# A change to a kernel

A Trainium2 kernel in raw Bass. Each change is traced through the code before it is run; then its result is given, and at the end why.

## The inputs

From the reference program:

~~~python
kernel_name = 'mk_seq_postln_d1_jaxref_r8_ae1b4d'
_drawn_inputs = setup_inputs
def setup_inputs(seed: int=0):
    np.random.seed(seed)
    _w = jnp.asarray
    def _L0_attn_setup():
        import jax, jax.numpy as jnp
        import numpy as np
        D_MODEL = 256
        H = 16
        D_K = D_MODEL // H
        key = jax.random.key(seed)
        ks = jax.random.split(key, 9)
        b, n, d = (2, 256, D_MODEL)
        s = 1.0 / np.sqrt(d)
        return {'x': jax.random.normal(ks[0], (b, n, d), jnp.float32), 'Wq': jax.random.normal(ks[1], (d, d), jnp.float32) * s, 'bq': jax.random.normal(ks[2], (d,), jnp.float32) * 0.01, 'Wk': jax.random.normal(ks[3], (d, d), jnp.float32) * s, 'bk': jax.random.normal(ks[4], (d,), jnp.float32) * 0.01, 'Wv': jax.random.normal(ks[5], (d, d), jnp.float32) * s, 'bv': jax.random.normal(ks[6], (d,), jnp.float32) * 0.01, 'Wo': jax.random.normal(ks[7], (d, d), jnp.float32) * s, 'bo': jax.random.normal(ks[8], (d,), jnp.float32) * 0.01}
    _L0_attn_in = _L0_attn_setup()
    def _L0_ffn_setup():
        import jax, jax.numpy as jnp
        import numpy as np
        B, S, H = (1, 128, 256)
        F = 128
        E = 16
        K = 2
        NS = 1
        ROUTE_SCALE = 1.0
        key = jax.random.key(seed)
        ks = jax.random.split(key, 8)
        def w(k, shape, fan_in):
            return jax.random.normal(k, shape, jnp.float32) * fan_in ** (-0.5)
        return {'hidden_states': jax.random.normal(ks[0], (B, S, H), jnp.float32), 'gate_w': w(ks[1], (H, E), H), 'expert_bias': jnp.zeros((E,), jnp.float32), 'shared_gate_w': w(ks[2], (H, F * NS), H), 'shared_up_w': w(ks[3], (H, F * NS), H), 'shared_down_w': w(ks[4], (F * NS, H), F * NS), 'experts_gate_up': w(ks[5], (E, H, 2 * F), H), 'experts_down': w(ks[6], (E, F, H), F)}
    _L0_ffn_in = _L0_ffn_setup()
    _d = {'L0_attn_x': _L0_attn_in['x'], 'L0_attn_Wq': _L0_attn_in['Wq'], 'L0_attn_bq': _L0_attn_in['bq'], 'L0_attn_Wk': _L0_attn_in['Wk'], 'L0_attn_bk': _L0_attn_in['bk'], 'L0_attn_Wv': _L0_attn_in['Wv'], 'L0_attn_bv': _L0_attn_in['bv'], 'L0_attn_Wo': _L0_attn_in['Wo'], 'L0_attn_bo': _L0_attn_in['bo'], 'L0_ffn_gate_w': _L0_ffn_in['gate_w'], 'L0_ffn_expert_bias': _L0_ffn_in['expert_bias'], 'L0_ffn_shared_gate_w': _L0_ffn_in['shared_gate_w'], 'L0_ffn_shared_up_w': _L0_ffn_in['shared_up_w'], 'L0_ffn_shared_down_w': _L0_ffn_in['shared_down_w'], 'L0_ffn_experts_gate_up': _L0_ffn_in['experts_gate_up'], 'L0_ffn_experts_down': _L0_ffn_in['experts_down']}
    _x0 = _d['L0_attn_x']
    _d['L0_attn_x'] = jax.random.normal(jax.random.fold_in(jax.random.key(seed), 1), (4, 1024, 256), dtype=_x0.dtype)
    del _x0
    return _d
def setup_inputs(seed=0):
    import zlib
    import numpy as np
    out = dict(_drawn_inputs(seed))
    spreads = {'L0_ffn_expert_bias': (0.0, 0.1)}
    factors = {'L0_attn_bq': 8.0, 'L0_attn_bk': 8.0}
    for name, (base, spread) in spreads.items():
        noise = np.random.default_rng([zlib.crc32(name.encode()), seed]).standard_normal(out[name].shape)
        drawn = base * np.exp(spread * noise) if base else spread * noise
        out[name] = jnp.asarray(drawn.astype(out[name].dtype))
    for name, factor in factors.items():
        out[name] = (out[name] * factor).astype(out[name].dtype)
    return out
~~~

## The kernel

This version passes the check below. Parts that the changes do not touch are left out, as marked.

~~~python
from contextlib import ExitStack
import numpy as np
import concourse.bass as bass
from concourse import mybir
F32 = mybir.dt.float32
BF16 = mybir.dt.bfloat16
I32 = mybir.dt.int32
U32 = mybir.dt.uint32
ALU = mybir.AluOpType
ACT = mybir.ActivationFunctionType
AX = mybir.AxisListType
CONSTANTS = 6
P = 128
B, N, D = 4, 1024, 256
H, DK = 16, 16
DC = D // P
GH = 4
GROUPS = H // GH
GW = GH * DK
STEPS = B * GROUPS
CH = 512
HALVES = N // CH
CT = CH // P
NT = N // P
TILES = B * NT
E, F, TOPK = 16, 128, 2
# ... lines 27 to 43 left out
STACKS = 3
# ... lines 45 to 54 left out
    order, n, done, spent = [], 0, 0, 0
# ... lines 56 to 82 left out
def ring_before(item, first, last, second=False):
    at = RING_USERS.index(item) - len(RING)
    while at >= 0:
        if present(RING_USERS[at], first, last):
            return RING_USERS[at], 0
        at -= len(RING)
    if first:
# ... lines 90 to 102 left out
    per = len(EARLY) / (6 * EARLY_CHUNKS)
    return list(range(round(slot * per), round((slot + 1) * per)))
SECTIONS = 2
CHUNKS = B * HALVES
SEC_CHUNKS = CHUNKS // SECTIONS
SEC_TILES = TILES // SECTIONS
SEC_BLOCKS = SEC_TILES * TOPK + E
# ... lines 110 to 121 stand in the diff
    eng.wait_ge(sem, value)
def wait_apart(eng, sem, value, waited):
    eng.wait_ge(sem, value)
    eng.sem_inc(waited, 1)
def staggered(eng, stages, count, base=0, turns=None, until=None, beside=None):
    lag = max(b for b, _ in stages)
    def turn(t, k2, r):
        for behind, stage in stages:
            if isinstance(t, int) and not base <= t - behind < base + count:
                continue
            stage(t - behind, k2 + (r - behind) // 2, (r - behind) % 2)
    low, high = turns or (base, base + count + lag)
    start = max(base + lag + 2, low)
    start += start % 2
    end = min(base + count, high, until or high) // 2 * 2
    if start >= end:
        start = end = high
    for t in range(low, start):
        turn(t, t // 2, t % 2)
    if start < end:
        with eng.Fori(start // 2, end // 2) as j:
            turn(2 * j, j, 0)
            turn(2 * j + 1, j, 1)
    for t in range(end, high):
        turn(t, t // 2, t % 2)
        if beside is not None:
            beside(t)
def build(nc, x, xT, Wq, bq, Wk, bk, Wv, bv, Wo, bo, gate_w, expert_bias, sg_w, su_w, sd_w, gu_w, down_w, out):
    with ExitStack() as ctx:
        def sb(name, shape, dt):
            return ctx.enter_context(nc.sbuf_tensor(name, shape, dt))
        def sem(name):
            return ctx.enter_context(nc.semaphore(name))
        def dram(name, shape, dt):
            return nc.dram_tensor(name, shape, dt, kind="Internal").ap()
        qk_parts = dram("qk_parts", (2, 3, B * D, N), BF16)
        y_sorted = [dram(f"y_sorted{g}", (SEC_ROWS, ROW), F32) for g in range(SECTIONS)]
        z_back = dram("z_back", (TRASH + TRASHES * P, D), F32)
        ps = ctx.enter_context(nc.psum_tensor("ps", [P, 8, CH], F32))
        wqk = sb("wqk", [P, 2, DC, D], F32)
        wv = sb("wv", [P, DC, D], F32)
        wo = sb("wo", [P, DC, D], F32)
        bqk = sb("bqk", [P, 2, DC], F32)
        bv_all = sb("bv_all", [P, D], F32)
        bo_all = sb("bo_all", [P, D], F32)
        gate = sb("gate", [P, DC, E], F32)
        ebias = sb("ebias", [P, E], F32)
        wsg = sb("wsg", [P, DC, F], F32)
        wsu = sb("wsu", [P, DC, F], F32)
        wsd = sb("wsd", [P, D], F32)
        wgu = sb("wgu", [P, E, DC, 2 * F], F32)
        wdn = sb("wdn", [P, E, D], F32)
        ident = sb("ident", [P, P], F32)
        ident_b = sb("ident_b", [P, P], BF16)
        mask_b = sb("mask_b", [P, P], BF16)
        before_b = sb("before_b", [P, P], BF16)
        ones_b = sb("ones_b", [P, P], BF16)
        iota_e = sb("iota_e", [P, E], F32)
        iota_blk = sb("iota_blk", [P, SEC_BLOCKS], F32)
        minus_half = sb("minus_half", [P, CT], F32)
        v_home = sb("v_home", [P, TILES * ROW], F32)
        v_all = v_home[:, 0:STEPS * NT * GW].rearrange("p (a b c) -> p a b c", b=NT, c=GW)
        y_rows_all = v_home[:, :].rearrange("p (t d) -> p t d", d=ROW)
        y_all = y_rows_all[:, :, 0:D]
        y_ids = y_rows_all[:, :, D:ROW].bitcast(I32)
        a_all = sb("a_all", [P, STEPS, NT, GW], F32)
        sh_all = a_all[:, :, :, :].rearrange("p a b c -> p (a b c)").rearrange("p (t d) -> p t d", d=D)
# ... lines 189 to 195 stand in the diff
            if len(dims) == 2:
                v = v.rearrange("p (a b) -> p a b", b=dims[1])
            if len(dims) == 3:
                v = v.rearrange("p (a b c) -> p a b c", b=dims[1], c=dims[2])
            return v
# ... lines 201 to 208 left out
        third = wgu[:, :, :, :].rearrange("p e c n -> p (e c n)")[:, 0:2 * GH * N // 2].bitcast(BF16) \
            .rearrange("p (s h t) -> p s h t", s=2, h=GH)
        qs = [stacks[:, 0, 0], stacks[:, 1, 0], third[:, 0]]
        ks = [stacks[:, 0, 1], stacks[:, 1, 1], third[:, 1]]
        ones_ready = sem("ones_ready")
        vg_ready = sem("vg_ready")
        stack_loaded = [sem(f"stack_loaded{r}") for r in range(STACKS)]
        def load_stacks(sp, i, r):
            for n, (qp, kp) in enumerate(PRODUCTS):
                for s, (dst, part) in enumerate(((qs, qp), (ks, kp))):
                    sp.dma_start(dst[r][n * DK:(n + 1) * DK],
                                 qk_parts[s, part, bass.ds(i * GW, GW), :]
# ... lines 221 to 265 left out
        def copy_maxima(dve, i, qc, bank):
            dve.wait_ge(mT_ready[qc], i + 1)
            wait_count(dve, m_loaded[qc], 48 * i)
            dve.tensor_copy(mT[qc][:, :], ps[0:3 * GH, bank, :].bitcast(BF16)[:, 0:CH]).then_inc(mT_copied[qc], 1)
# ... lines 270 to 288 left out
        def load_max(sp, i, r, qc):
            sp.wait_ge(mT_copied[qc], i + 1)
            for part in range(3):
                sp.dma_start(qs[r][KS + part:KS + part + 1, :, qc * CH:(qc + 1) * CH],
                             mT[qc][part * GH:(part + 1) * GH, :]).then_inc(m_loaded[qc], 16)
        with ExitStack() as c1:
# ... lines 295 to 310 left out
            def _(sp):
                def load(c, b, half):
                    wait_count(sp, v_ready[1], c - 1)
                    sp.dma_start(xt[half], xT_v[:, :, bass.ds(c * CH, CH)]).then_inc(xt_loaded[half], 16)
                def store(c, b, half):
                    for t in range(4):
                        sp.wait_ge(lo_ready, c * 4 + t + 1)
                        sp.dma_start(
                            qk_parts[t // 2, :, bass.ds(b * D + (t % 2) * P, P), half * CH:(half + 1) * CH]
                            .rearrange("r p t -> p r t"), parts[t]).then_inc(stored[t], 16)
# ... lines 321 to 331 left out
            def _(pool):
# ... lines 333 to 337 left out
                pool.memset(minus_half[:, :], -0.5).then_inc(const_zeroed, 1)
# ... lines 339 to 353 left out
                def low(c, b, half):
# ... lines 355 to 363 left out
            def _(act):
                for i, (w, bias) in enumerate(((Wq, bq), (Wk, bk))):
                    act.dma_start(wqk[:, i], w.rearrange("(c p) n -> p c n", p=P)).then_inc(wqk_loaded[i], 16)
                    act.dma_start(bqk[:, i], bias).then_inc(bqk_loaded, 16)
# ... lines 368 to 378 left out
                def high(c, t):
                    act.wait_ge(proj_ready[t], c + 1)
                    wait_count(act, stored[t], 16 * c)
                    act.activation(parts[t][:, 0, :], ps[:, t, :], ACT.Identity,
                                   bias=bqk[:, t // 2, t % 2:t % 2 + 1]).then_inc(hi_ready, 1)
                def middle(c, t):
                    act.wait_ge(rest_ready[t], c + 1)
                    act.activation(parts[t][:, 1, :], rest[t], ACT.Copy).then_inc(mid_ready, 1)
# ... lines 387 to 430 left out
            def _(pe):
# ... lines 432 to 444 left out
                def project(c, b, half):
# ... lines 446 to 456 left out
                    for i in range(2):
# ... lines 458 to 460 left out
                        for j in range(2):
                            tt = 2 * i + j
                            for h in range(DC):
                                mm = pe.matmul(ps[:, 4 + i, j * D:(j + 1) * D],
# ... lines 465 to 467 left out
                        if isinstance(c, int):
                            early(c, 4 + i)
# ... lines 470 to 476 stand in the diff
            score_ready = sem("score_ready")
            exp_done = sem("exp_done")
# ... lines 479 to 486 left out
            def _(sp):
                def step(i, r, more=True, load=True):
                    load_max(sp, i, r, 1)
                    if more:
                        if load:
                            wait_count(sp, pv_done, NU * i)
                            load_stacks(sp, i + 2, (r + 2) % STACKS)
# ... lines 494 to 512 stand in the diff
                pool.memset(blank, 0.0).then_inc(blank_ready, 1)
                pool.wait_ge(blank_ready, 1)
                pool.iota(blank[:, :, D:ROW].bitcast(I32), [[P, TRASHES], [0, ROW - D]], base=TRASH,
                          channel_multiplier=1).then_inc(blank_ready, 1)
                def mask(i, u):
                    off = P * (UNITS[u][1] - CT * UNITS[u][0])
                    s = (u % PSLOTS) * GH
                    wait_apart(pool, exp_done, 2 * (NU * i + u) + 2, pool_waited)
                    blk_ = probs[:, s:s + GH, off:off + P]
                    pool.affine_select(out=blk_, in_=blk_, compare_op=ALU.is_ge, fill=0.0, base=0,
                                       pattern=[[0, GH], [1, P]], channel_multiplier=-1).then_inc(masked, 1)
                def step(i, r, more=True):
                    for u in DIAG[:CT]:
                        mask(i, u)
                    if more:
                        wait_count(pool, pv_done, NU * (i - 1))
                        values(pool, i + 1, (r + 1) % STACKS)
                    for u in DIAG[CT:]:
                        mask(i, u)
                for i in range(STACKS + 1):
                    step(i, i % STACKS)
                with pool.Fori(1, 4) as j:
                    for q in range(STACKS):
                        step(STACKS * j + q + 1, (q + 1) % STACKS)
                step(13, 13 % STACKS)
# ... lines 538 to 540 left out
            def _(act):
                def exp(i, u):
# ... lines 543 to 545 left out
                    for pair in range(2):
                        act.wait_ge(score_ready, 2 * (NU * i + u) + pair + 1)
                        act.activation(probs[:, s + 2 * pair:s + 2 * pair + 2, off:CH],
                                       ps[:, SCORE_BANK + 2 * pair:SCORE_BANK + 2 * pair + 2, off:CH],
                                       ACT.Exp, scale=float(DK) ** -0.5).then_inc(exp_done, 1)
                def copy_out(i, qc):
                    act.wait_ge(pv_done, NU * i + (CT if qc == 0 else NU))
                    wait_count(act, oT_ready, 2 * i + qc - 1)
                    act.activation(oT[qc][:, :], ps[:, OUT_BANK, :], ACT.Copy).then_inc(o_copied, 1)
                def step(i, prev=True):
                    for u in range(NU):
                        exp(i, u)
                        if u == 0 and prev:
                            copy_out(i - 1, 1)
                        if u == CT:
                            copy_out(i, 0)
# ... lines 562 to 567 left out
            def _(dve):
# ... lines 569 to 578 left out
                def step(i, first=False, last=False):
                    max_parts(dve, i, 1)
                    for item in ORDER:
                        what, n, _ = item
                        if item not in RING_USERS or not present(item, first, last):
                            continue
                        if what == "max":
                            piece_maximum(dve, i + 1, n, ring_bank(item))
                            if n == NM0 - 1:
                                max_parts(dve, i + 1, 0)
                        elif what == "turn_max":
                            copy_maxima(dve, i + 1 - n, n, ring_bank(item))
                        else:
                            normalise(i - n, n)
# ... lines 593 to 598 left out
            def _(pe):
# ... lines 600 to 640 left out
                def step(i, k3, r, first=False, last=False, second=False):
                    pe.wait_ge(vg_ready, i + 1)
                    for item in ORDER:
                        what, n, pair = item
                        if item == ("max", 0, 0) and not last:
                            pe.wait_ge(stack_loaded[(r + 1) % STACKS], 192 * (k3 + (r + 1) // STACKS) + 192)
                        if what == "scores":
                            scores(i, r, n, pair)
                        elif what == "weigh":
                            if n >= 0:
                                weigh(i, r, n)
                            elif not first:
                                weigh(i - 1, (r - 1) % STACKS, NU - 1)
                        elif present(item, first, last):
                            ring_free(i, item, first, last, second)
                            if what == "max":
                                piece_scores(pe, i + 1, (r + 1) % STACKS, n, ring_bank(item))
                            elif what == "turn_max":
                                turn_maxima(pe, i + 1 - n, n, ring_bank(item))
                            else:
                                turn_out(i - n, n)
# ... lines 662 to 671 stand in the diff
                turn_out(STEPS - 1, 1)
        held.close()
        scores_all = sb("scores_all", [P, TILES, E], F32)
        chosen = sb("chosen", [P, TOPK, TILES], F32)
        weight = sb("weight", [P, TOPK, TILES], F32)
        row_of = sb("row_of", [P, TOPK, TILES], U32)
        block_expert = sb("block_expert", [P, SECTIONS * SEC_BLOCKS], U32)
        with ExitStack() as c3:
            def small(name, shape, dt=F32):
                return c3.enter_context(nc.sbuf_tensor(name, shape, dt))
            attn = [piece(1024 * r, CT, D) for r in range(2)]
            attnT = [piece(2048 + 1024 * r, DC, CH) for r in range(2)]
            xr = [piece(4096 + 1024 * r, CT, D) for r in range(2)]
            res = [piece(6144 + 1024 * r, CT, D) for r in range(2)]
            yT = [small(f"yT{r}", [P, DC, CH]) for r in range(2)]
            stats = small("stats", [P, CT, 6])
            moments = [small(f"moments{r}", [P, CT, 2]) for r in range(2)]
            rstd = [small(f"rstd{r}", [P, CT]) for r in range(2)]
            enl = small("enl", [P, CT, E])
            biased = small("biased", [P, CT, E])
            top = small("top", [P, CT, 8])
            top_at = small("top_at", [P, CT, 8], U32)
            gact = [wqk[:, r, :, :].rearrange("p c n -> p (c n)") for r in range(2)]
            TE = SEC_TILES * E
# ... lines 696 to 698 left out
            pick = [by_tile(picks_at[:, TE * j:TE * (j + 1)]) for j in range(TOPK)]
            at = 2 * TE
            sorting = small("sorting", [P, at + SEC_BLOCKS + (2 * TOPK + 1) * SEC_TILES])
            run = [by_tile(sorting[:, TE * j:TE * (j + 1)]) for j in range(2)]
            over = piece(4096, SEC_BLOCKS, E)
            before_blk = sorting[:, at:at + SEC_BLOCKS]
            at += SEC_BLOCKS
            row_f, top_s = [sorting[:, at + k * TOPK * SEC_TILES:at + (k + 1) * TOPK * SEC_TILES]
                            .rearrange("p (j t) -> p j t", j=TOPK) for k in range(2)]
            at += 2 * TOPK * SEC_TILES
            sum_s = sorting[:, at:at + SEC_TILES]
            cnt = [bv_all[:, E * j:E * (j + 1)] for j in range(8)]
            cnt_i = [bv_all[:, E * (8 + j):E * (9 + j)].bitcast(I32) for j in range(2)]
            pick_b = small("pick_b", [P, SEC_TILES, E], BF16)
            ys = [piece(2 * ROW * r, 2, ROW) for r in range(2)]
            ysT = [piece(1040 + 512 * r, DC, 2, P) for r in range(2)]
# ... lines 715 to 728 stand in the diff
            attn_ready = sem("attn_ready")
            aT_ready = sem("aT_ready")
            aT_copied = sem("aT_copied")
# ... lines 732 to 751 left out
            scattered = [[[sem(f"scattered{g}_{j}_{q}") for q in range(2)] for j in range(TOPK)]
                         for g in range(SECTIONS)]
            ids_written = sem("ids_written")
            home_ready = sem("home_ready")
            gate_ready = sem("gate_ready")
            up_ready = sem("up_ready")
            gact_ready = sem("gact_ready")
            hid_ready = sem("hid_ready")
# ... lines 760 to 766 stand in the diff
            gx_ready = sem("gx_ready")
            hx_ready = sem("hx_ready")
            hxT_ready = sem("hxT_ready")
# ... lines 770 to 772 left out
            gathered = [sem(f"gathered{r}") for r in range(ZSLOTS)]
            first_added = sem("first_added")
            both_added = sem("both_added")
            stats2_ready = sem("stats2_ready")
# ... lines 777 to 782 stand in the diff
            o_v = out.rearrange("b (t p) d -> p (b t) d", p=P)
# ... lines 784 to 790 stand in the diff
                low, high = [4 * (s - LAST_FROM) // 3 for s in (t, t + 1)]
                return [u for u in range(low, high) if 0 <= u < tiles]
            blk = c3.enter_context(nc.Block())
            @blk.sync
            def _(sp):
                def load_x(c, b, r):
                    wait_count(sp, res_ready, c - 1)
                    sp.dma_start(xr[r], x_v[:, bass.ds(c * CT, CT), :]).then_inc(x_loaded[r], 16)
                staggered(sp, [(0, load_x)], CHUNKS, turns=(0, 2))
                sp.dma_start(wgu[:, :, :, :].rearrange("p e c n -> p (e c) n"),
                             gu_w.rearrange("e (c p) n -> p (e c) n", p=P)).then_inc(wgu_loaded, 16)
                staggered(sp, [(0, load_x)], CHUNKS, turns=(2, CHUNKS))
                def load_z(u):
                    wait_count(sp, both_added, u - ZSLOTS + 1)
# ... lines 805 to 822 stand in the diff
                        wait_count(sp, home_ready, n - 1)
                        sp.dma_start(ys[r], y_rows[g][:, bass.ds(2 * n - g * SEC_BLOCKS, 2), :])\
                            .then_inc(ys_loaded[r], 16)
                    for j in range(TOPK):
                        for q in range(2):
# ... lines 828 to 834 stand in the diff
                for c in range(CHUNKS):
                    sp.wait_ge(out_stored[c], 16)
            @blk.gpsimd
            def _(pool):
                def add_bias(c, b, r):
                    pool.wait_ge(x_loaded[r], 16 * b + 16)
                    pool.tensor_tensor(xr[r], xr[r], bo_all[:, :].unsqueeze(1).broadcast_to((P, CT, D)),
                                       ALU.add).then_inc(xb_ready, 1)
                def deviation(c, b, r):
# ... lines 844 to 846 left out
                    pool.tensor_tensor(rstd[r][:, :], rstd[r][:, :], minus_half[:, :], ALU.pow)\
                        .then_inc(rstd_ready, 1)
# ... lines 849 to 902 stand in the diff
                    wait_count(act, aT_ready, c - 1)
                    act.activation(attn[r].rearrange("p t (g e) -> p t g e", g=GROUPS),
                                   a_all[:, bass.ds(b * GROUPS, GROUPS), r * CT:(r + 1) * CT, :]
                                   .rearrange("p g t e -> p t g e"), ACT.Copy).then_inc(attn_ready, 1)
                def copy_attn(c, b, r):
                    act.wait_ge(aT_ready, c + 1)
                    wait_count(act, wo_ready, 2 * c - 2)
                    act.activation(attnT[r], ps[:, 0:2, :], ACT.Copy).then_inc(aT_copied, 1)
                def save_y(c, b, r):
                    act.wait_ge(y_ready, c + 1)
                    act.activation(y_all[:, bass.ds(c * CT, CT), :], res[r], ACT.Copy).then_inc(y_saved, 1)
                def copy_y(c, b, r):
                    act.wait_ge(yT_ready, c + 1)
                    wait_count(act, logit_ready, c - 1)
                    act.activation(yT[r][:, :, :], ps[:, 4:6, :], ACT.Copy).then_inc(yT_copied, 1)
                    act.wait_ge(yT_copied, c + 1)
                    act.activation(yT_all[:, :, bass.ds(c * CH, CH)], yT[r][:, :, :], ACT.Copy).then_inc(yT_saved, 1)
                def exp(c, b, r):
                    act.wait_ge(logit_ready, c + 1)
                    wait_count(act, route_step, RS * (c - 1) + 1)
                    act.activation(enl[:, :, :], ps[:, 6, 0:CT * E].rearrange("p (t e) -> p t e", e=E), ACT.Exp,
                                   scale=-1.0).then_inc(enl_ready, 1)
# ... lines 925 to 928 left out
                def turned(n, k2, r):
                    act.wait_ge(ysT_ready, n + 1)
                    wait_count(act, gu_ready, n - 1)
                    act.activation(ysT[r].rearrange("p h k t -> p (h k t)"), ps[:, r, :], ACT.Copy)\
                        .then_inc(ysT_copied, 1)
                def silu(n, k2, r):
                    act.wait_ge(gu_ready, n + 1)
                    wait_count(act, hx_ready, n - 1)
                    act.activation(gx[r], ps[:, 2 + r, :].rearrange("p (k c) -> p k c", k=2)[:, :, 0:F], ACT.Silu)\
# ... lines 938 to 945 stand in the diff
                              turns=(low, high))
                chunk_turns(0, CHUNKS + 1)
# ... lines 948 to 950 left out
                gate(1, 0, 1)
                exp(CHUNKS - 2, B - 1, 0)
# ... lines 953 to 962 stand in the diff
                    wait_count(dve, yT_ready, c - 1)
                    wait_count(dve, y_saved, c - 1)
                    dve.wait_ge(xb_ready, c + 1)
                    for i in range(2):
                        dve.wait_ge(wo_ready, 2 * c + i + 1)
                        ins = dve.tensor_tensor(res[r][:, 2 * i:2 * i + 2, :],
                                                ps[:, 2 + i, :].rearrange("p (t d) -> p t d", d=D),
# ... lines 970 to 977 left out
                def norm(c, b, r):
                    dve.wait_ge(rstd_ready, c + 1)
                    for t in range(CT):
                        ins = dve.tensor_scalar(res[r][:, t, :], res[r][:, t, :],
                                                moments[r][:, t, 0:1], rstd[r][:, t:t + 1], ALU.subtract, ALU.mult)
                    ins.then_inc(y_ready, 1)
                def route(c, b, r):
                    tiles = bass.ds(c * CT, CT)
# ... lines 986 to 1009 left out
                def pick_experts(g):
                    dve.wait_ge(route_step, RS * SEC_CHUNKS * (g + 1))
# ... lines 1012 to 1051 left out
                def rows(g, up_to, first):
# ... lines 1053 to 1057 left out
                    link(dve.tensor_tensor(base, base, first.unsqueeze(1).broadcast_to((P, SEC_TILES, E)), ALU.add))
                    for j in range(TOPK):
                        link(dve.tensor_tensor(prod, pick[j], base, ALU.mult))
                        link(dve.tensor_reduce(row_f[:, j, :], prod, AX.X, ALU.add))
                    dve.tensor_copy(row_of[:, :, tiles_of(g)], row_f).then_inc(rows_ready, 1)
                def block_experts(g, ends):
                    link(dve.tensor_tensor(over, iota_blk[:, :].unsqueeze(2).broadcast_to((P, SEC_BLOCKS, E)),
                                           ends.unsqueeze(1).broadcast_to((P, SEC_BLOCKS, E)), ALU.is_ge))
                    link(dve.tensor_reduce(before_blk, over, AX.X, ALU.add))
                    link(dve.tensor_scalar(before_blk, before_blk, float(E - 1), None, ALU.min))
                    dve.tensor_copy(block_expert[:, g * SEC_BLOCKS:(g + 1) * SEC_BLOCKS], before_blk)\
                        .then_inc(blocks_ready, 1)
                def shared_hidden(c):
                    dve.wait_ge(gact_ready, c + 1)
                    dve.wait_ge(up_ready, c + 1)
                    dve.tensor_tensor(gact[c % 2], gact[c % 2], ps[:, 4 * (c % 2) + 1, :], ALU.mult)\
                        .then_inc(hid_ready, 1)
                def shared_add(c):
                    for i in range(2):
                        dve.wait_ge(down_ready, 2 * c + i + 1)
                        dve.wait_ge(y_saved, c + 1)
                        tiles = slice(c * CT + 2 * i, c * CT + 2 * i + 2)
# ... lines 1080 to 1085 stand in the diff
                    dve.tensor_tensor(hx[r], gx[r], ps[:, 2 + r, :].rearrange("p (k c) -> p k c", k=2)[:, :, F:2 * F],
                                      ALU.mult).then_inc(hx_ready, 1)
                def hidden_turned(n, k2, r):
                    dve.wait_ge(hxT_ready, n + 1)
                    wait_count(dve, z_ready, n - 1)
                    dve.tensor_copy(hxT[r], ps[:, 4 + r, 0:2 * P].rearrange("p (k t) -> p k t", k=2))\
# ... lines 1092 to 1101 stand in the diff
                    dve.scalar_tensor_tensor(a[:, t, :], z[:, 1, :], weight[:, 1, u:u + 1], a[:, t, :],
                                             ALU.mult, ALU.add).then_inc(both_added, 1)
# ... lines 1104 to 1115 stand in the diff
                        ins.then_inc(out_ready, 1)
                def last_stage(t):
                    for u in last_tiles(t, SEC_TILES + NORM_BEHIND):
                        if u < SEC_TILES:
                            combine(u)
                        if u >= NORM_BEHIND:
                            second_norm(u - NORM_BEHIND)
                def chunk_turns(low, high):
                    staggered(dve, [(1, norm), (0, residual), (3, route)], CHUNKS, turns=(low, high))
# ... lines 1125 to 1149 left out
                shared_add(5)
                weights(1)
                shared_hidden(7)
# ... lines 1153 to 1166 stand in the diff
                    pe.wait_ge(attn_ready, c + 1)
                    wait_count(pe, aT_copied, c)
                    for h in range(DC):
# ... lines 1170 to 1173 left out
                def project(c, b, r):
                    pe.wait_ge(aT_copied, c + 1)
                    wait_count(pe, res_ready, c)
                    for i in range(2):
                        for t in (2 * i, 2 * i + 1):
                            for h in range(DC):
                                mm = pe.matmul(ps[:, 2 + i, (t % 2) * D:(t % 2 + 1) * D],
# ... lines 1181 to 1227 left out
                def turn_rows(n, k2, r):
                    pe.wait_ge(ys_loaded[r], 16 * k2 + 16)
# ... lines 1230 to 1285 left out
                pe.wait_ge(blocks_ready, SECTIONS)
# ... lines 1287 to 1290 left out
def kernel(**inputs):
# ... lines 1292 to 1305 left out
    for name in _INS:
        a = _np.ascontiguousarray(given[name])
        arrays[f"in_{name}"] = a
        args.append(nc.dram_tensor(f"in_{name}", a.shape, _mybir.dt.from_np(a.dtype), kind="ExternalInput").ap())
    args.append(nc.dram_tensor("out_0", (B, N, D), _mybir.dt.float32, kind="ExternalOutput").ap())
# ... lines 1311 to 1313 left out
~~~

## The check

Each version is built for the chip and then run in the instruction-level simulator with its race detector on. The run must end, and the outputs must be finite and agree with the reference within bounds. A version can fail by a data race, a semaphore race, a deadlock, NaN or inf, wrong values, a read of memory that it has not written, or a refusal by the build. The simulator fills memory that was never written with NaN and refuses most reads of bytes that still belong to an earlier tile. The race detector takes semaphore waits and drains, with what follows from them, as order. Queue order serves between TensorE's matmuls and transposes, except in the row-tile case below; on another engine it does not order a compute instruction's write after an earlier compute instruction's read, whatever the distance. It also counts as data races, when nothing orders them, two engines on one PSUM bank and 32-partition quadrant, reads included; two matmuls from different row tiles of one tiling mode into one bank and quadrant; and two Pool instructions in which different Q7 cores both read or both write the same 16 partitions, the cores being counted from each operand's start partition. A wait on an engine's compute instruction covers its earlier compute instructions. Most reads of SBUF or PSUM bytes last written under another tensor's name are refused, padding included.

## Change 1, to the kernel above

~~~diff
--- before.py
+++ after.py
@@ -110,12 +110,12 @@
 SEC_PAIRS = SEC_BLOCKS // 2
 SEC_ROWS = SEC_BLOCKS * P
 PAIRS = SECTIONS * SEC_PAIRS
-FILLS = 4
 ROW = D + 4
 TRASH = TOPK * TILES * P
-TRASHES = 4
+TRASHES = 8
+FILLS = SEC_BLOCKS // TRASHES
 ZSLOTS = 5
-IDS = 6
+ZS = 4
 def wait_count(eng, sem, value):
     if isinstance(value, int) and value <= 0:
         return
@@ -189,7 +189,7 @@
         stacks = sb("stacks", [P, 2, 2, GH, N], BF16)
         yT_all = stacks[:, :, :, :, :].rearrange("p a b c d -> p (a b c d)").bitcast(F32) \
             .rearrange("p (c t) -> p c t", c=DC)
-        work = sb("work", [P, 7168 + TRASHES * ROW], F32)
+        work = sb("work", [P, 8208], F32)
         def piece(at, *dims):
             n = int(np.prod(dims))
             v = work[:, at:at + n]
@@ -470,7 +470,8 @@
                 staggered(pe, [(0, project)], CHUNKS, until=CHUNKS - 4)
         with ExitStack() as c2:
             probs = piece(0, PSLOTS * GH, CH)
-            blank = piece(7168, TRASHES, ROW)
+            blank = wgu[:, :, :, :].rearrange("p e c n -> p (e c n)")[:, GH * N:GH * N + TRASHES * ROW] \
+                .rearrange("p (b d) -> p b d", d=ROW)
             SCORE_BANK, OUT_BANK = 0, 6
             blank_ready = sem("blank_ready")
             blank_stored = sem("blank_stored")
@@ -494,19 +495,15 @@
                         load_max(sp, i + 1, (r + 1) % STACKS, 0)
                 step(0, 0)
                 sp.wait_ge(blank_ready, 2)
-                with sp.Fori(0, FILLS) as j:
-                    for q in range(STACKS):
-                        step(STACKS * j + q + 1, (q + 1) % STACKS)
-                        if q < SECTIONS:
-                            part = SEC_ROWS // FILLS
-                            for a in range(part // (P * TRASHES)):
-                                sp.dma_start(y_sorted[q][bass.ds(j * part + a * P * TRASHES, P * TRASHES), :]
-                                             .rearrange("(b p) d -> p b d", p=P), blank)\
-                                    .then_inc(blank_stored, 16)
-                step(13, 13 % STACKS)
+                for i in range(1, 14):
+                    step(i, i % STACKS)
+                    g, fill = divmod(i - 1, FILLS)
+                    if g < SECTIONS:
+                        sp.dma_start(y_sorted[g][fill * P * TRASHES:(fill + 1) * P * TRASHES, :]
+                                     .rearrange("(b p) d -> p b d", p=P), blank).then_inc(blank_stored, 16)
                 step(14, 14 % STACKS, load=False)
                 step(15, 15 % STACKS, more=False)
-                sp.wait_ge(blank_stored, 16 * SECTIONS * SEC_ROWS // (P * TRASHES))
+                sp.wait_ge(blank_stored, 16 * SECTIONS * FILLS)
             @blk.gpsimd
             def _(pool):
                 pool.memset(vg[2][:, :, :, DK:32], 1.0).then_inc(ones_ready, 1)
@@ -662,10 +659,8 @@
                 step(0, 0, 0, first=True)
                 step(1, 0, 1, second=True)
                 pe.wait_ge(ones_ready, 2 * STACKS)
-                with pe.Fori(0, 4) as j:
-                    for q in range(STACKS):
-                        step(STACKS * j + q + 2, j + (q + 2) // STACKS, (q + 2) % STACKS)
-                step(14, 4, 14 % STACKS)
+                for i in range(2, STEPS - 1):
+                    step(i, i // STACKS, i % STACKS)
                 step(15, 5, 15 % STACKS, last=True)
                 weigh(STEPS - 1, 15 % STACKS, NU - 1)
                 pe.wait_ge(a_written, 2 * STEPS - 1)
@@ -715,14 +710,16 @@
             gx = [piece(2064 + 256 * r, 2, F) for r in range(2)]
             hx = [piece(2576 + 256 * r, 2, F) for r in range(2)]
             hxT = [piece(3088 + 256 * r, 2, P) for r in range(2)]
-            zs = [piece(3600 + 512 * r, 2, D) for r in range(2)]
-            home = small("home", [P, IDS, 2], U32)
-            zg = [piece(4624 + 512 * r, TOPK, D) for r in range(ZSLOTS)]
-            acc = [yT[r][:, :, :].rearrange("p c t -> p (c t)").rearrange("p (t d) -> p t d", d=D) for r in range(2)]
-            acc.append(piece(7184, CT, D))
+            zs = [piece(3600 + 512 * r, 2, D) for r in range(ZS)]
+            home = small("home", [P, 2 * PAIRS], U32)
+            zg = [piece(5648 + 512 * r, TOPK, D) for r in range(ZSLOTS)]
+            acc_all = stacks[:, :, :, :, :].rearrange("p a b c d -> p (a b c d)").bitcast(F32) \
+                .rearrange("p (t d) -> p t d", d=D)
+            acc = [acc_all[:, c * CT:(c + 1) * CT, :] for c in range(CHUNKS)]
             moments2 = [small(f"second_moments{r}", [P, CT, 2]) for r in range(2)]
             stats2 = small("second_stats", [P, CT, 6])
             rstd2 = [small(f"second_rstd{r}", [P, CT]) for r in range(2)]
+            shift2 = [small(f"second_shift{r}", [P, CT]) for r in range(2)]
             wgu_loaded = sem("wgu_loaded")
             x_loaded = [sem(f"x_loaded{r}") for r in range(2)]
             xb_ready = sem("xb_ready")
@@ -760,7 +757,7 @@
             down_ready = sem("down_ready")
             shared_done = sem("shared_done")
             ys_loaded = [sem(f"ys_loaded{r}") for r in range(2)]
-            z_stored = [sem(f"z_stored{r}") for r in range(2)]
+            z_stored = [sem(f"z_stored{r}") for r in range(ZS)]
             ysT_ready = sem("ysT_ready")
             ysT_copied = sem("ysT_copied")
             gu_ready = sem("gu_ready")
@@ -777,6 +774,8 @@
             moments2_ready = sem("moments2_ready")
             rstd2_step = sem("rstd2_step")
             rstd2_ready = sem("rstd2_ready")
+            normed = sem("normed")
+            shift_step = sem("shift_step")
             out_ready = sem("out_ready")
             out_stored = [sem(f"out_stored{c}") for c in range(CHUNKS)]
             x_v = x.rearrange("b (t p) d -> p (b t) d", p=P)
@@ -784,7 +783,8 @@
             RS = 4 + 2 * CT
             y_rows = [y_sorted[g].rearrange("(n p) d -> p n d", p=P) for g in range(SECTIONS)]
             z_tiles = z_back[0:TRASH, :].rearrange("(j t p) d -> p t j d", j=TOPK, p=P)
-            LAST_FROM = SEC_PAIRS + 6
+            LAST_FROM = SEC_PAIRS + 7
+            SENT_BEFORE = 12
             COUNT_BANK = 7
             NORM_BEHIND = CT + 3
             def last_tiles(t, tiles=SEC_TILES):
@@ -805,18 +805,17 @@
                     sp.dma_start(zg[u % ZSLOTS], z_tiles[:, u]).then_inc(gathered[u % ZSLOTS], 16)
                 def store(c):
                     sp.wait_ge(out_ready, c + 1)
-                    sp.dma_start(o_v[:, c * CT:(c + 1) * CT, :], acc[c % len(acc)]).then_inc(out_stored[c], 16)
+                    sp.dma_start(o_v[:, c * CT:(c + 1) * CT, :], acc[c]).then_inc(out_stored[c], 16)
                 def z_complete(g):
-                    for r in range(2):
-                        sp.wait_ge(z_stored[r], 32 * (g + 1) * SEC_PAIRS // 2)
+                    for r in range(ZS):
+                        sp.wait_ge(z_stored[r], 32 * (g + 1) * SEC_PAIRS // ZS)
                 def beside_rows(n):
                     if n == LAST_FROM:
                         z_complete(0)
                     for u in last_tiles(n):
                         load_z(u)
-                    c, left = divmod(n - (LAST_FROM + 10), 3)
-                    if 0 <= c < SEC_CHUNKS and left == 0:
-                        store(c)
+                    if n == PAIRS - 1:
+                        store(0)
                 for g in range(SECTIONS):
                     def load_rows(n, k2, r):
                         wait_count(sp, ysT_ready, n - 1)
@@ -828,7 +827,8 @@
                             sp.wait_ge(scattered[g][j][q], 16 * SEC_TILES // 2)
                     staggered(sp, [(0, load_rows)], SEC_PAIRS, base=g * SEC_PAIRS,
                               until=LAST_FROM if g else None, beside=beside_rows if g else None)
-                store(SEC_CHUNKS - 1)
+                for c in range(1, SEC_CHUNKS):
+                    store(c)
                 z_complete(1)
                 for u in range(SEC_TILES, TILES):
                     load_z(u)
@@ -849,54 +849,57 @@
                 def write_ids(j, low, high):
                     pool.iota(y_ids[:, low:high, :], [[P, high - low], [0, ROW - D]], base=(j * TILES + low) * P,
                               channel_multiplier=1).then_inc(ids_written, 1)
-                def scatter(g, j, q):
-                    low = g * SEC_TILES + q * SEC_TILES // 2
-                    high = low + SEC_TILES // 2
-                    if j == 1:
+                def scatter(g, i):
+                    j, t = divmod(i, SEC_TILES)
+                    q, first = divmod(t, SEC_TILES // 2)
+                    t += g * SEC_TILES
+                    if j == 1 and first == 0:
                         pool.wait_ge(scattered[g][0][q], 16 * SEC_TILES // 2)
-                        write_ids(1, low, high)
+                        write_ids(1, t, t + SEC_TILES // 2)
                         pool.wait_ge(ids_written, 2 * g + q + 2)
-                    for t in range(low, high):
-                        pool.indirect_dma_start(
-                            out=y_sorted[g], out_offset=bass.IndirectOffsetOnAxis(ap=row_of[:, j, t:t + 1], axis=0),
-                            in_=y_rows_all[:, t, :], in_offset=None).then_inc(scattered[g][j][q], 16)
-                def take_home(n):
-                    wait_count(pool, z_stored[n % 2], 32 * ((n - IDS) // 2 + 1))
-                    pool.wait_ge(ys_loaded[n % 2], 16 * (n // 2) + 16)
-                    pool.tensor_copy(home[:, n % IDS, :], ys[n % 2][:, :, D].bitcast(U32)).then_inc(home_ready, 1)
+                    pool.indirect_dma_start(
+                        out=y_sorted[g], out_offset=bass.IndirectOffsetOnAxis(ap=row_of[:, j, t:t + 1], axis=0),
+                        in_=y_rows_all[:, t, :], in_offset=None).then_inc(scattered[g][j][q], 16)
                 def send_home(n):
                     pool.wait_ge(home_ready, n + 1)
                     pool.wait_ge(z_copied, n + 1)
                     for k in range(2):
                         pool.indirect_dma_start(
-                            out=z_back, out_offset=bass.IndirectOffsetOnAxis(ap=home[:, n % IDS, k:k + 1], axis=0),
-                            in_=zs[n % 2][:, k, :], in_offset=None).then_inc(z_stored[n % 2], 16)
-                def second_deviation(c):
+                            out=z_back, out_offset=bass.IndirectOffsetOnAxis(ap=home[:, 2 * n + k:2 * n + k + 1], axis=0),
+                            in_=zs[n % ZS][:, k, :], in_offset=None).then_inc(z_stored[n % ZS], 16)
+                def second_deviation(c, shifted=False):
                     r = c % 2
                     pool.wait_ge(moments2_ready, CT * c + CT)
+                    if c >= SEC_CHUNKS + 2:
+                        pool.wait_ge(normed, CT * (c - 1 - SEC_CHUNKS))
                     pool.tensor_scalar(rstd2[r][:, :], moments2[r][:, :, 1], EPS, None, ALU.add)\
                         .then_inc(rstd2_step, 1)
                     pool.wait_ge(rstd2_step, c + 1)
-                    pool.tensor_tensor(rstd2[r][:, :], rstd2[r][:, :], minus_half[:, :], ALU.pow)\
-                        .then_inc(rstd2_ready, 1)
+                    last = pool.tensor_tensor(rstd2[r][:, :], rstd2[r][:, :], minus_half[:, :], ALU.pow)
+                    if shifted:
+                        last.then_inc(shift_step, 1)
+                        pool.tensor_scalar(shift2[r][:, :], moments2[r][:, :, 0], -1.0, None, ALU.mult)\
+                            .then_inc(shift_step, 1)
+                        pool.wait_ge(shift_step, 2 * (c + 1 - SEC_CHUNKS))
+                        last = pool.tensor_tensor(shift2[r][:, :], shift2[r][:, :], rstd2[r][:, :], ALU.mult)
+                    last.then_inc(rstd2_ready, 1)
                 write_ids(0, 0, TILES)
                 staggered(pool, [(0, add_bias), (1, deviation)], CHUNKS)
                 pool.wait_ge(ids_written, 1)
+                SCATTERS = TOPK * SEC_TILES
                 for g in range(SECTIONS):
                     pool.wait_ge(rows_ready, g + 1)
-                    for j in range(TOPK):
-                        for q in range(2):
-                            scatter(g, j, q)
-                for t in range(PAIRS + 3):
-                    if t < PAIRS:
-                        take_home(t)
-                    c, left = divmod(t - (LAST_FROM + 5), 3)
+                    for i in range(SCATTERS if g == 0 else SENT_BEFORE):
+                        scatter(g, i)
+                for n in range(PAIRS):
+                    send_home(n)
+                    if n < SCATTERS - SENT_BEFORE:
+                        scatter(1, SENT_BEFORE + n)
+                    c, left = divmod(n - (LAST_FROM + 2), 3)
                     if 0 <= c < SEC_CHUNKS and left == 0:
                         second_deviation(c)
-                    if t >= 3:
-                        send_home(t - 3)
                 for c in range(SEC_CHUNKS, CHUNKS):
-                    second_deviation(c)
+                    second_deviation(c, shifted=True)
             @blk.scalar
             def _(act):
                 def gather_heads(c, b, r):
@@ -938,8 +941,8 @@
                         .then_inc(gx_ready, 1)
                 def result(n, k2, r):
                     act.wait_ge(z_ready, n + 1)
-                    wait_count(act, z_stored[r], 32 * k2)
-                    act.activation(zs[r], ps[:, 6 + r, :].rearrange("p (k d) -> p k d", k=2), ACT.Copy)\
+                    wait_count(act, z_stored[n % ZS], 32 * (n // ZS))
+                    act.activation(zs[n % ZS], ps[:, 6 + r, :].rearrange("p (k d) -> p k d", k=2), ACT.Copy)\
                         .then_inc(z_copied, 1)
                 def chunk_turns(low, high):
                     staggered(act, [(0, gather_heads), (0, copy_attn), (2, save_y), (2, copy_y), (3, exp)], CHUNKS,
@@ -953,10 +956,15 @@
                 exp(CHUNKS - 1, B - 1, 1)
                 staggered(act, [(0, gate)], CHUNKS, turns=(2, CHUNKS))
                 act.wait_ge(wgu_loaded, 16)
-                staggered(act, [(0, turned), (1, silu), (3, result)], PAIRS)
+                staggered(act, [(0, turned), (1, silu), (3, result)], PAIRS, until=2)
                 for c in range(SEC_CHUNKS, CHUNKS):
-                    act.wait_ge(out_ready, c + 1)
-                    act.dma_start(o_v[:, c * CT:(c + 1) * CT, :], acc[c % len(acc)]).then_inc(out_stored[c], 16)
+                    act.wait_ge(rstd2_ready, c + 1)
+                    for t in range(CT):
+                        act.activation(acc[c][:, t, :], acc[c][:, t, :], ACT.Identity,
+                                       scale=rstd2[c % 2][:, t:t + 1], bias=shift2[c % 2][:, t:t + 1])\
+                            .then_inc(normed, 1)
+                    act.wait_ge(normed, CT * (c + 1 - SEC_CHUNKS))
+                    act.dma_start(o_v[:, c * CT:(c + 1) * CT, :], acc[c]).then_inc(out_stored[c], 16)
             @blk.vector
             def _(dve):
                 def residual(c, b, r):
@@ -1080,6 +1088,9 @@
                         dve.tensor_tensor(sh_all[:, tiles, :], y_all[:, tiles, :],
                                           ps[:, 2 + i, :].rearrange("p (t d) -> p t d", d=D),
                                           ALU.add).then_inc(shared_done, 1)
+                def take_home(n, k2, r):
+                    dve.wait_ge(ys_loaded[r], 16 * k2 + 16)
+                    dve.tensor_copy(home[:, bass.ds(2 * n, 2)], ys[r][:, :, D].bitcast(U32)).then_inc(home_ready, 1)
                 def hidden(n, k2, r):
                     dve.wait_ge(gx_ready, n + 1)
                     wait_count(dve, hxT_ready, n - 1)
@@ -1092,10 +1103,8 @@
                         .then_inc(hxT_copied, 1)
                 def combine(u):
                     c, t = u // CT, u % CT
-                    z, a = zg[u % ZSLOTS], acc[c % len(acc)]
+                    z, a = zg[u % ZSLOTS], acc[c]
                     dve.wait_ge(gathered[u % ZSLOTS], 16 * (u // ZSLOTS + 1))
-                    if t == 0 and c >= len(acc):
-                        dve.wait_ge(out_stored[c - len(acc)], 16)
                     dve.scalar_tensor_tensor(a[:, t, :], z[:, 0, :], weight[:, 0, u:u + 1], sh_all[:, u, :],
                                              ALU.mult, ALU.add).then_inc(first_added, 1)
                     dve.wait_ge(first_added, u + 1)
@@ -1104,12 +1113,14 @@
                     dve.wait_ge(both_added, u + 1)
                     dve.bn_stats(stats2[:, t, :], a[:, t, :]).then_inc(stats2_ready, 1)
                     dve.wait_ge(stats2_ready, u + 1)
+                    if t == 0:
+                        wait_count(dve, rstd2_ready, c - 1)
                     dve.bn_aggr(moments2[c % 2][:, t, :], stats2[:, t, :]).then_inc(moments2_ready, 1)
                 def second_norm(u):
                     c, t = u // CT, u % CT
                     if t == 0:
                         dve.wait_ge(rstd2_ready, c + 1)
-                    a = acc[c % len(acc)][:, t, :]
+                    a = acc[c][:, t, :]
                     ins = dve.tensor_scalar(a, a, moments2[c % 2][:, t, 0:1],
                                             rstd2[c % 2][:, t:t + 1], ALU.subtract, ALU.mult)
                     if t == CT - 1:
@@ -1153,14 +1164,10 @@
                 shared_add(6)
                 block_experts(1, ends)
                 shared_add(7)
-                staggered(dve, [(0, hidden), (1, hidden_turned)], PAIRS, until=LAST_FROM // 2 * 2, beside=last_stage)
+                staggered(dve, [(0, take_home), (1, hidden), (2, hidden_turned)], PAIRS, until=LAST_FROM // 2 * 2,
+                          beside=last_stage)
                 for u in range(SEC_TILES, TILES):
                     combine(u)
-                    if u % CT == 1 and u > SEC_TILES + CT:
-                        for v in range(u - 1 - CT, u - 1):
-                            second_norm(v)
-                for v in range(TILES - CT, TILES):
-                    second_norm(v)
             @blk.tensor
             def _(pe):
                 def turn_attn(c, b, r):
~~~

### Trace

1. The diff, hunk by hunk.
 - Constants: TRASHES 8, FILLS = 48//8 = 6, IDS gone, ZS = 4.
 - `work` is a fixed 8208 floats. `blank` moves to `wgu` floats 4096..6176.
 - c2 SP loop and c2 PE loop are unrolled; there are 12 fill DMAs.
 - `zs` has 4 slots, `home` is [P, 96], `zg` starts at 5648, `acc` is 8 regions of `stacks`, and `shift2` is new.
 - Four `z_stored`, plus `normed` and `shift_step`. LAST_FROM = 31, SENT_BEFORE = 12.
 - SP: stores move, and z_complete covers four semaphores. Pool: scatters of section 1 are interleaved with sends, and a shift is computed.
 - ACT: expert loop is unrolled; it normalises chunks 4 to 7. DVE: gains `take_home`, loses the second-half norms and the `out_stored` wait.

2. Space. The old `work` was 7168+1040 = 8208, so it is unchanged. `home` grows by 336 bytes, and `shift2` is two small tiles. Pieces: `zs` ends at 3600+2048 = 5648, `zg` ends at 5648+2560 = 8208, and `res` ends at 8192. All fit.

3. Does `blank` hit `third`? `third` takes `0:2*GH*N//2` = 0..4096 and `blank` starts at GH*N = 4096; its end, 6176, is below 8192. The pool memset and iota write it in full, SP waits `blank_ready` 2, and SP waits 16*2*6 = 192 on `blank_stored` before the c2 block ends, ahead of the `wgu` load. Lines 201-208 could place another alias in `wgu`; they are left out.

4. Fills. i = 1..13 gives i-1 = 0..12; divmod by 6 gives g = 0,1 for twelve fills, and i = 13 gives g = 2, skipped. Each covers 1024 rows and 6*1024 = 6144 = SEC_ROWS. Steps 14 and 15 stay. PE: old i = 3j+q+2 with k3 = j+(q+2)//3 equals i//3; range(2, 15) includes the old step 14 with k3 = 4. Same sequence.

5. Trash rows in `z_back`: can two sends in flight write one trash row? Block b carries ids TRASH+(b mod 8)*128+p, so pair n shares them with pair n-4 (48 is a multiple of 8, so section 1 continues the pattern). `wait_count(act, z_stored[n % ZS], 32 * (n // ZS))` puts send n-4 complete before result n, and `send_home(n)` waits `z_copied` n+1. The table has TRASH+1024 rows. The same wait protects `zs` reuse, and keeps each semaphore to one pair in flight.

6. List indexing needs integers. ACT with until=2: end = 2, start = 6, so start = end = high = 51 and every turn is plain Python. Fine.

7. New `zs[2]`, `zs[3]` bytes (4624..5648) overlap `over` (4096..4864) and `xr`. ACT writes them after `z_ready`, and PE waits `blocks_ready` SECTIONS, raised by the copy that follows the linked reads of `over`; DVE's residual reads of `xr` are earlier on that same engine, and that wait covers them.

8. `acc` shares `stacks` with `yT_all`. Are PE reads finished at combine(0)? DVE has run `shared_hidden(7)`, waiting `gact_ready` 8 and `up_ready` 8, before the expert loop, so gate and up matmuls of every chunk are complete. Regions are 8*4*256 = 8192 floats, exactly `stacks`, each used once; the removed `out_stored` wait had protected only reuse.

9. `take_home` on DVE. ids stay below 9216, exact through fp32. `ys[r]` is waited with 16*k2+16; SP's load n waits `home_ready` n-1, so take n-2 is done. Columns of `home` are written once and the pool waits `home_ready` n+1. The register-based slice 2n, width 2, stays under 96.

10. Deadlock through section 1 scatters? scatter(1, 12+n) follows send_home(n), the last at n = 19. Load 24 waits for them all. send_home(19) needs result(19), ACT turn 22, needing turned(22) and DVE's hidden_turned(19) at turn 21. All need loads below 24. The PE stage list is left out; a lag of 3 or 4 reaches turn_rows at most 23, which is available.

11. Scatter counters. i = 16: j = 1, first = 0, waits scattered[g][0][0] at 128 = 8 DMAs, rewrites ids, waits `ids_written` 2g+q+2: 2, 3, 4, 5 against one initial write plus one per half. Correct. Scatters of section 1 write `y_sorted[1]` while SP reads `y_sorted[0]`.

12. Tail timing. DVE's plain turns run 30..49. last_tiles gives u = 0 at 31, 1 at 32, 2 and 3 at 33, 6 and 7 at 36, 22 at 48. second_norm(0) at turn 36 waits `rstd2_ready` 1, from the pool after send_home(33), which needs result(33) at ACT turn 36 and hidden_turned(33) at DVE turn 35. turned(36) needs load 36, already taken by DVE. Chunks 1, 2, 3 shift this by three turns: u = 11 at 39, 15 at 42, 19 at 45 against pool n = 36, 39, 42. The pool's wait for combine(4c+3) matches DVE turn 33+3c. No cycle appears.

13. SP tail. z_complete(0) at n = 31 waits 32*24/4 = 192, six pairs per slot; send 23 needs only ACT turn 26. store(0) comes after load 47; stores 1..3 need second_norm(15) at DVE turn 48, which needs no further row. z_complete(1) waits 384 = 12 pairs per slot.

14. `moments2` reuse. combine(8) rewrites tile 0 of slot 0 after second_norm(0) ran at u = 7. Queue order alone would not serve a write after a read, but combine(8) waits `stats2_ready` 9, an instruction later than that norm, which covers it. The pool's reads are covered by the new `wait_count(dve, rstd2_ready, c - 1)`: c = 6 waits 5, so deviation(4) is done.

15. `rstd2` and `shift2` reuse. deviation(2) waits `moments2_ready` 12, after second_norm(3) at u = 10. deviation(4), (5) come after the DVE tail. deviation(6) waits `normed` 4 and deviation(7) waits 8, so ACT has read the slot. Pool's read after write waits `shift_step` 2, 4, 6, 8, with two increments per chunk. ACT waits `rstd2_ready` 5..8, attached to the last instruction.

16. ACT computes a*rstd + (-mean*rstd), the same norm. The Trainium skill's "ScalarE: Activation LUTs" allows `[128,1]` pointers for scale and bias. Its DMA waits `normed` 4, 8, 12, 16. `out_ready` now counts only four, and only `store(0..3)` waits it. Pool, DVE and ACT form no cycle: normed 4 needs only rstd2_ready 5.

17. Weighing. No printed line shows a fault. The riskiest accesses are `acc` over `yT_all`, closed by `dve.wait_ge(up_ready, c + 1)` at c = 7, and reused trash rows, closed by the `z_stored[n % ZS]` wait. What remains open is an unseen alias in `wgu` above float 4096 and the hidden PE stage order. The forecast is that the version passes.

Verdict before the run: it passes the check (chance of passing: 84 in 100).

### Result

The version passed the check. It also gave the right result on a Trainium2 chip.

## Why change 1 passed

A near version failed with a data race:

~~~text
RaceCondition: Single-core race (core 0)
WRITE(z_back) without proper synchronization with prior op WRITE(z_back) that updates z_stored3 to 80, but this WRITE only waited on z_stored3 >= 64. Both are SDMA packets (numbered per (queue, engine) ring, over the whole run, in the order their producers registered them): prior is packet #77 on SWDGE queue 0 (qPoolDynamic) engine 8; current is packet #83 on SWDGE queue 0 (qPoolDynamic) engine 8: same ring (engine 8), but no packet from #77 up to (not including) #83 carries DMB or WB, and a bit on the later packet itself orders nothing before it. Remedy: DMB or WB on the earlier packet (or on [cut]
[cut]
~~~

From that version to this one (the hunks that bear on the fault; one other is left out):

~~~diff
--- before.py
+++ after.py
@@ -111,8 +111,8 @@
 SEC_ROWS = SEC_BLOCKS * P
 PAIRS = SECTIONS * SEC_PAIRS
-FILLS = 4
 ROW = D + 4
 TRASH = TOPK * TILES * P
-TRASHES = 4
+TRASHES = 8
+FILLS = SEC_BLOCKS // TRASHES
 ZSLOTS = 5
 ZS = 4
@@ -471,5 +471,6 @@
         with ExitStack() as c2:
             probs = piece(0, PSLOTS * GH, CH)
-            blank = piece(7168, TRASHES, ROW)
+            blank = wgu[:, :, :, :].rearrange("p e c n -> p (e c n)")[:, GH * N:GH * N + TRASHES * ROW] \
+                .rearrange("p (b d) -> p b d", d=ROW)
             SCORE_BANK, OUT_BANK = 0, 6
             blank_ready = sem("blank_ready")
@@ -495,17 +496,13 @@
                 step(0, 0)
                 sp.wait_ge(blank_ready, 2)
-                with sp.Fori(0, FILLS) as j:
-                    for q in range(STACKS):
-                        step(STACKS * j + q + 1, (q + 1) % STACKS)
-                        if q < SECTIONS:
-                            part = SEC_ROWS // FILLS
-                            for a in range(part // (P * TRASHES)):
-                                sp.dma_start(y_sorted[q][bass.ds(j * part + a * P * TRASHES, P * TRASHES), :]
-                                             .rearrange("(b p) d -> p b d", p=P), blank)\
-                                    .then_inc(blank_stored, 16)
-                step(13, 13 % STACKS)
+                for i in range(1, 14):
+                    step(i, i % STACKS)
+                    g, fill = divmod(i - 1, FILLS)
+                    if g < SECTIONS:
+                        sp.dma_start(y_sorted[g][fill * P * TRASHES:(fill + 1) * P * TRASHES, :]
+                                     .rearrange("(b p) d -> p b d", p=P), blank).then_inc(blank_stored, 16)
                 step(14, 14 % STACKS, load=False)
                 step(15, 15 % STACKS, more=False)
-                sp.wait_ge(blank_stored, 16 * SECTIONS * SEC_ROWS // (P * TRASHES))
+                sp.wait_ge(blank_stored, 16 * SECTIONS * FILLS)
             @blk.gpsimd
             def _(pool):
~~~

The weakest place is the shared trash rows of `z_back`. Padding rows keep the ids that the fill gave them. With `TRASHES = 8`, block b sends its padding to trash block b mod 8, so pair n meets pair n-4. In `result`, `wait_count(act, z_stored[n % ZS], 32 * (n // ZS))` puts pair n-4's sends complete before `z_copied`, and `send_home(n)` waits for `z_copied`. One wait thus guards both the `zs` slot and the trash rows.

The near version had `ZS = 4` but `TRASHES = 4`, so pair n met pair n-2 while its wait still reached only n-4. `z_stored3` reaches 80 at the first send of pair 11, block 22. The later write is likely pair 13's block 26: both are 2 mod 4. Pair 13's own slot wait is on `z_stored1`; on `z_stored3` it inherits only 64, pair 7 complete. With eight trash blocks, block 22 next meets block 30, pair 15, which waits for `z_stored3` at 96.

The kernel before the change had four trash blocks but two `zs` slots, so its `wait_count(act, z_stored[r], 32 * k2)` covered n-2.

The message shows that sharing a ring did not order the two writes, as neither packet #77 nor any later one before #83 carries a DMB or WB bit. The Trainium skill's "DMA: Bandwidth & Descriptors" agrees that two DMAs on one engine and queue are not ordered, and names the completion semaphore as the ordering that a kernel author has.

The trace in hindsight. The forecast was right. Step 5 decided it: it asked whether two sends in flight could share a trash row, found the distance of four pairs, and closed it with the `z_stored` wait that the near version's message concerns. Recounted: 6 fills per section, `z_complete` at 192 and 384, DVE plain turns 30 to 49, `second_norm(0)` at turn 36, `normed` 4 and 8 for chunks 6 and 7. Step 3 left open an alias of `wgu` in omitted lines, and step 10 assumed a PE stage lag of 3 or 4; the pass settles both for the simulator, and the correct chip run found no wrong result from either.

To carry over. When a staging ring is deepened and its reuse wait is also what orders writes to shared dump rows, check that the dump rows repeat no sooner than the ring: here trash blocks divided by two blocks per pair must be at least `ZS`.
